# A change to a kernel

A Trainium2 kernel in raw Bass for eight cores. Each change is traced through the code before it is run; then its result is given, and at the end why.

## The inputs

From the reference program:

~~~python
kernel_name = 'mk_seq_postln_d1_jaxref_2048_bb01e1'
def setup_inputs(seed: int = 0):
    np.random.seed(seed)
    _w = jnp.asarray
    def _L0_attn_setup():
        import jax, jax.numpy as jnp
        import numpy as np
        D_MODEL = 2048
        N_HEADS = 16
        HEAD_DIM = D_MODEL // N_HEADS
        WINDOW = 256
        G = 16
        LN_EPS = 1e-05
        def _sparse_mask(T, dtype=jnp.float32):
            i = jnp.arange(T)[:, None]
            j = jnp.arange(T)[None, :]
            band = (j <= i) & (j >= i - WINDOW + 1)
            neg = jnp.array(-jnp.inf, dtype)
            mask = jnp.full((G + T, G + T), neg, dtype)
            mask = mask.at[:G, :].set(0.0)
            mask = mask.at[:, :G].set(0.0)
            mask = mask.at[G:, G:].set(jnp.where(band, jnp.array(0.0, dtype), neg))
            return mask
        key = jax.random.key(seed)
        ks = jax.random.split(key, 6)
        B, T, D = (2, 2048, D_MODEL)
        s = 1.0 / np.sqrt(D)
        return {'x': jax.random.normal(ks[0], (B, T, D), jnp.float32), 'global_tokens': jax.random.normal(ks[1], (1, G, D), jnp.float32) * 0.02, 'ln_scale': jnp.ones((D,), jnp.float32), 'ln_bias': jnp.zeros((D,), jnp.float32), 'Wq': jax.random.normal(ks[2], (D, D), jnp.float32) * s, 'Wk': jax.random.normal(ks[3], (D, D), jnp.float32) * s, 'Wv': jax.random.normal(ks[4], (D, D), jnp.float32) * s, 'Wo': jax.random.normal(ks[5], (D, D), jnp.float32) * s}
    _L0_attn_in = _L0_attn_setup()
    def _L0_ffn_setup():
        import jax, jax.numpy as jnp
        import numpy as np
        DIM = 2048
        HID = 5632
        ZERO_POINT = 128.0
        def _qlinear(x, wq, scale):
            W = (wq.astype(jnp.float32) - ZERO_POINT) * scale[:, None]
            return jnp.einsum('bsd,hd->bsh', x, W)
        key = jax.random.key(seed)
        ks = jax.random.split(key, 7)
        B, S = (4, 2048)
        sg = jax.random.uniform(ks[1], (HID,)) * (0.02 / np.sqrt(DIM)) + 0.0001
        su = jax.random.uniform(ks[3], (HID,)) * (0.02 / np.sqrt(DIM)) + 0.0001
        sd = jax.random.uniform(ks[5], (DIM,)) * (0.02 / np.sqrt(HID)) + 0.0001
        return {'x': jax.random.normal(ks[0], (B, S, DIM), dtype=jnp.float32), 'wq_gate': jax.random.randint(ks[2], (HID, DIM), 0, 256, dtype=jnp.int32), 's_gate': sg, 'wq_up': jax.random.randint(ks[4], (HID, DIM), 0, 256, dtype=jnp.int32), 's_up': su, 'wq_down': jax.random.randint(ks[6], (DIM, HID), 0, 256, dtype=jnp.int32), 's_down': sd}
    _L0_ffn_in = _L0_ffn_setup()
    _d = {
        "L0_attn_x": _L0_attn_in["x"],
        "L0_attn_global_tokens": _L0_attn_in["global_tokens"],
        "L0_attn_ln_scale": _L0_attn_in["ln_scale"],
        "L0_attn_ln_bias": _L0_attn_in["ln_bias"],
        "L0_attn_Wq": _L0_attn_in["Wq"],
        "L0_attn_Wk": _L0_attn_in["Wk"],
        "L0_attn_Wv": _L0_attn_in["Wv"],
        "L0_attn_Wo": _L0_attn_in["Wo"],
        "L0_ffn_wq_gate": _L0_ffn_in["wq_gate"],
        "L0_ffn_s_gate": _L0_ffn_in["s_gate"],
        "L0_ffn_wq_up": _L0_ffn_in["wq_up"],
        "L0_ffn_s_up": _L0_ffn_in["s_up"],
        "L0_ffn_wq_down": _L0_ffn_in["wq_down"],
        "L0_ffn_s_down": _L0_ffn_in["s_down"],
    }
    _x0 = _d["L0_attn_x"]
    _d["L0_attn_x"] = jax.random.normal(jax.random.fold_in(jax.random.key(seed), 1), (8, 2048, 2048), dtype=_x0.dtype)
    del _x0
    return _d
~~~

## The kernel

This version passes the check below. Parts that the changes do not touch are left out, as marked.

~~~python
import numpy as np
import ml_dtypes
import concourse.bass as bass
import concourse.mybir as mybir
from concourse.bass_utils import run_bass_kernel_spmd
F32 = mybir.dt.float32
BF16 = mybir.dt.bfloat16
I32 = mybir.dt.int32
AX = mybir.AxisListType
AF = mybir.ActivationFunctionType
ALU = mybir.AluOpType
bfdt = ml_dtypes.bfloat16
D = 2048
T = 2048
NH = 16
HD = 128
G = 16
HID = 5632
NHB = HID // 128
NCK = NHB // 4
WIN = 256
NT = T // 128
NB = T // 512
ND = D // 128
EPS = 1e-5
QSCALE = float(HD) ** -0.5
NEG = -1.0e30
KB = 1024
SW = 400
class Sem:
    def __init__(self, nc, name):
        self.g = nc.semaphore(name)
        self.h = self.g.__enter__()
        self.n = 0
    @property
    def tok(self):
        return (self, self.n)
class Queues:
    def __init__(self, done):
        self.done = done
# ... lines 41 to 49 left out
    def op(self, who, fn, *toks, inc=True):
        need = self._need(who, toks)
        sem = self.done[who] if inc else None
        if sem is not None:
            sem.n += 1
        self.q[who].append((need, fn, sem, 1))
        return (sem, sem.n) if sem is not None else None
    def dma(self, who, sem, out, in_, *toks):
        need = self._need(who, toks)
        sem.n += 16
        self.q[who].append((need, lambda e: e.dma_start(out=out, in_=in_), sem, 16))
        return (sem, sem.n)
    def wait(self, who, *toks):
        self.q[who].append((self._need(who, toks), None, None, 0))
    def emit(self, blk):
        for who, put in (("pe", blk.tensor), ("dve", blk.vector), ("act", blk.scalar),
                         ("sp", blk.sync), ("pool", blk.gpsimd)):
            def body(e, items=self.q[who]):
                for need, fn, sem, k in items:
                    for s, n in need:
                        e.wait_ge(s.h, n)
                    if fn is not None:
                        ins = fn(e)
                        if sem is not None:
                            ins.then_inc(sem.h, k)
            put(body)
def build_nc():
    nc = bass.Bass("TRN2", target_bir_lowering=False)
    x_in = nc.dram_tensor("x", [T, D], F32, kind="ExternalInput").ap()
    g_in = nc.dram_tensor("g", [128, ND * G], F32, kind="ExternalInput").ap()
    lnw_in = nc.dram_tensor("lnw", [128, ND], F32, kind="ExternalInput").ap()
    lnb_in = nc.dram_tensor("lnb", [128, ND], F32, kind="ExternalInput").ap()
    wq_in = nc.dram_tensor("wq", [NH, 128, D], F32, kind="ExternalInput").ap()
    wk_in = nc.dram_tensor("wk", [NH, 128, D], F32, kind="ExternalInput").ap()
    wv_in = nc.dram_tensor("wv", [NH // 2, 128, ND * 256], F32, kind="ExternalInput").ap()
    wo_in = nc.dram_tensor("wo", [4, 128, ND * 512], F32, kind="ExternalInput").ap()
    wg_in = nc.dram_tensor("wg", [NHB, 128, D], I32, kind="ExternalInput").ap()
    wu_in = nc.dram_tensor("wu", [NHB, 128, D], I32, kind="ExternalInput").ap()
    wd_in = nc.dram_tensor("wd", [4, NCK, 128, 2048], I32, kind="ExternalInput").ap()
    sg_in = nc.dram_tensor("sgv", [128, NHB], F32, kind="ExternalInput").ap()
    su_in = nc.dram_tensor("suv", [128, NHB], F32, kind="ExternalInput").ap()
    sd_in = nc.dram_tensor("sdv", [128, D], F32, kind="ExternalInput").ap()
    id_in = nc.dram_tensor("ident", [128, 128], BF16, kind="ExternalInput").ap()
    mk_in = nc.dram_tensor("mask", [128, 256], F32, kind="ExternalInput").ap()
    out_dram = nc.dram_tensor("out", [T, D], F32, kind="ExternalOutput").ap()
    r2_dram = nc.dram_tensor("r2sp", [T, D], F32, kind="Internal").ap()
    ao_dram = nc.dram_tensor("aosp", [NH, 128, T], BF16, kind="Internal").ap()
    v2_dram = nc.dram_tensor("v2sp", [4, 8, 128, 512], F32, kind="Internal").ap()
    def sems(name, n):
        return [Sem(nc, "%s%d" % (name, i)) for i in range(n)]
    s_c = sems("s_c", 4)
    s_g = Sem(nc, "s_g")
    s_sd = Sem(nc, "s_sd")
    s_x = sems("s_x", 4)
    s_wqk = sems("s_wqk", 4)
# ... lines 105 to 122 stand in the diff
    def sba(name, cols, dt):
        return outer.enter_context(nc.sbuf_tensor(name, [128, cols], dt))
    ident = sba("identt", 128, BF16)
    lnw = sba("lnwt", ND, F32)
    lnb = sba("lnbt", ND, F32)
    sgt = sba("sgtt", NHB, F32)
    sut = sba("sutt", NHB, F32)
    epsv = sba("epsvt", 1, F32)
    smt = sba("smt", 8 * 32, F32)
    pb = [outer.enter_context(nc.psum_tensor("pb%d" % i, [128, 512], F32)) for i in range(8)]
    base = (nc.sbuf_base + 63) // 64 * 64
    def at(name, cols, dt, off):
        return nc.alloc_sbuf_tensor_at(name, [128, cols], dt, offset=base + off)
    X2, HM, GU, WD, TP, SD = 0, 64 * KB, 152 * KB, 176 * KB, 192 * KB, 196 * KB
    xnfm = at("xnfmt", ND * T, BF16, X2)
    xt = [at("xt%d" % i, D, F32, HM + 8 * KB * i) for i in range(4)]
    n1 = [at("n1t%d" % i, D, BF16, HM + 32 * KB + 4 * KB * i) for i in range(8)]
    wqk = [at("wqkt%d" % i, D, BF16, HM + 64 * KB + 4 * KB * i) for i in range(4)]
    wvt = at("wvt", ND * 256, BF16, WD + 8 * KB)
    qb = [at("qbt%d" % i, T, BF16, GU + (16 - 16 * i) * KB) for i in range(2)]
    kb = [at("kbt%d" % i, T, BF16, GU + (20 - 16 * i) * KB) for i in range(2)]
    vb = [at("vbt%d" % i, NT * 256, BF16, (WD, GU + 8 * KB)[i]) for i in range(2)]
    A0 = HM + 80 * KB
    sm = [at("smx%d" % i, SW, F32, A0 + 1600 * i) for i in range(3)]
    pt = [at("ptt%d" % i, 512, BF16, A0 + 4800 + 1024 * i) for i in range(3)]
    A1 = TP
    pn = [at("pnt%d" % i, 512, BF16, A1 + 1024 * i) for i in range(3)]
    aostg = [at("aostg%d" % i, 512, BF16, A1 + 3072 + 1024 * i) for i in range(2)]
    vg = [at("vgt%d" % i, 256, BF16, A1 + 5120 + 512 * i) for i in range(2)]
    kg = [at("kgt%d" % i, G, BF16, A1 + 6144 + 64 * i) for i in range(2)]
    rsum = [at("rsumt%d" % i, 4, F32, A1 + 6272 + 32 * i) for i in range(3)]
    mask = at("maskt", 256, F32, A1 + 6400)
    g_fm = at("g_fmt", ND * G, BF16, A1 + 7424)
# ... lines 156 to 171 stand in the diff
    def stat_slot(i):
        o = i * 32
        return dict(st=smt[:, o:o + 24], ag=smt[:, o + 24:o + 26], mean=smt[:, o + 24:o + 25],
                    var=smt[:, o + 25:o + 26], sq=smt[:, o + 26:o + 27],
                    rstd=smt[:, o + 27:o + 28], blk=lambda k: smt[:, o + 6 * k:o + 6 * k + 6])
    def rstd_of(sl, *toks):
        t1 = op("dve", lambda e: e.bn_aggr(sl["ag"], sl["st"]), *toks)
        t2 = op("act", lambda e: e.activation(sl["sq"], sl["var"], AF.Sqrt,
                                              bias=epsv[:, 0:1]), t1)
        return op("dve", lambda e: e.reciprocal(sl["rstd"], sl["sq"]), t2)
    def rstd_exp_ln(sl, *toks):
        t1 = op("dve", lambda e: e.bn_aggr(sl["ag"], sl["st"]), *toks)
        t2 = op("act", lambda e: e.activation(sl["sq"], sl["var"], AF.Ln, bias=epsv[:, 0:1]), t1,
                t_eps)
        return op("act", lambda e: e.activation(sl["rstd"], sl["sq"], AF.Exp, scale=-0.5), t2)
    t_id = dma("act", s_c[0], ident[:, :], id_in[:, :])
    dma("act", s_c[1], lnw[:, :], lnw_in[:, :])
    t_ln = dma("act", s_c[1], lnb[:, :], lnb_in[:, :])
    t_mask = dma("act", s_c[2], mask[:, :], mk_in[:, :])
# ... lines 191 to 193 left out
    t_x1 = {}
    t_n1 = {}
    t_n1free = {}
    t_wqk = {}
    t_wqkfree = {}
    t_wv = {}
    t_wvfree = {}
    def load_x1(tt):
        t_x1[tt] = dma("sp", s_x[tt % 4], xt[tt % 4][:, :], x_in[tt * 128:(tt + 1) * 128, :],
                       t_n1.get(tt - 4))
    def wslot(h, q):
        return 2 * (h % 2) + q
    def load_wqk(h, *toks):
        for q, src in ((0, wk_in), (1, wq_in)):
            s = wslot(h, q)
            t_wqk[(h, q)] = dma("pool", s_wqk[s], wqk[s][:, :], src[h],
                                t_wqkfree.get((h - 2, q)), *toks)
    def load_wv(j):
        t_wv[j] = dma("pool", s_wv, wvt[:, :], wv_in[j], t_wvfree.get(j - 1))
# ... lines 213 to 251 stand in the diff
                else:
# ... lines 253 to 274 stand in the diff
    t_v = {}
    t_vg = {}
    t_s = {}
    t_pv = {}
    npj = [0]
    def pj_bank():
        npj[0] += 1
        return (0, 1)[npj[0] % 2]
    def proj_kq(h, q, b):
        w = wqk[wslot(h, q)]
        bank = pj_bank()
        dst = (kb, qb)[q][h % 2]
        for dc in range(ND):
            t1 = op("pe", lambda e, dc=dc: e.matmul(
                pb[bank][:, :], w[:, dc * 128:(dc + 1) * 128],
                xnfm[:, dc * T + b * 512:dc * T + (b + 1) * 512],
                start=(dc == 0), stop=(dc == ND - 1)),
                t_wqk[(h, q)], *t_xn[b].values(), bfree.get(bank), inc=(dc == ND - 1))
            if dc < ND - 1:
                yield 2
        t_wqkfree[(h, q)] = t1
        bfree[bank] = t_kq[(h, q, b)] = op("act", lambda e: e.activation(
            dst[:, b * 512:(b + 1) * 512], pb[bank][:, :], AF.Copy,
            scale=QSCALE if q else 1.0), t1, t_s.get((h - 2, NT - 1)))
        yield 2
    def proj_kg(h):
        w = wqk[wslot(h, 0)]
        bank = pj_bank()
        def f(e):
            for dc in range(ND):
                ins = e.matmul(pb[bank][:, 0:G], w[:, dc * 128:(dc + 1) * 128],
                               g_fm[:, dc * G:(dc + 1) * G], start=(dc == 0), stop=(dc == ND - 1))
            return ins
        t1 = op("pe", f, t_wqk[(h, 0)], t_g, bfree.get(bank))
        bfree[bank] = t_kg[h] = op("act", lambda e: e.copy(kg[h % 2][:, :], pb[bank][:, 0:G]),
                                   t1, t_s.get((h - 2, NT - 1)))
        yield 2
    def proj_v(j, tt, who):
        bank = pj_bank()
        dst = vb[j % 2]
# ... lines 315 to 321 left out
        t_wvfree[j] = t1
        out = dst[:, tt * 256:(tt + 1) * 256]
        if who == "act":
            t2 = op("act", lambda e: e.copy(out, pb[bank][:, 0:256]), t1,
                    t_pv.get((2 * j - 3, NT - 1)))
        else:
            t2 = op("dve", lambda e: e.tensor_copy(out, pb[bank][:, 0:256]), t1,
                    t_pv.get((2 * j - 3, NT - 1)))
        bfree[bank] = t_v[(j, tt)] = t2
        yield 1
    def proj_vg(j):
        bank = pj_bank()
        def f(e):
            for dc in range(ND):
                ins = e.matmul(pb[bank][0:G, 0:256], g_fm[:, dc * G:(dc + 1) * G],
                               wvt[:, dc * 256:(dc + 1) * 256], start=(dc == 0), stop=(dc == ND - 1))
            return ins
        t1 = op("pe", f, t_wv[j], t_g, bfree.get(bank))
        t_wvfree[j] = t1
        bfree[bank] = t_vg[j] = op("dve", lambda e: e.tensor_copy(vg[j % 2][0:G, :], pb[bank][0:G, 0:256]),
                                   t1, t_zero, t_pv.get((2 * j - 3, NT - 1)))
        yield 16
# ... lines 344 to 347 left out
    t_ao = {}
# ... lines 349 to 353 left out
        lo, par, bank = lo_of(t), h % 2, 2 + u % 2
        def f(e):
            e.matmul(pb[bank][:, lo:384], qb[par][:, t * 128:(t + 1) * 128],
                     kb[par][:, (t - 2) * 128 + lo:(t + 1) * 128], start=True, stop=True)
            return e.matmul(pb[bank][:, 384:SW], qb[par][:, t * 128:(t + 1) * 128], kg[par][:, :],
                            start=True, stop=True)
        t1 = op("pe", f, t_kq[(h, 0, t // 4)], t_kq[(h, 1, t // 4)], t_kg[h], bfree.get(bank))
        t_s[(h, t)] = t1
# ... lines 362 to 368 left out
        t2 = op("dve", lambda e: e.tensor_tensor(edge, edge, mk, ALU.add), t1, t_mask)
        t3 = op("dve", lambda e: e.tensor_reduce(r[:, 0:1], pb[bank][:, lo:SW], AX.X, ALU.max,
                                                 negate=True), t2, t_exp.get(u - 3))
        bfree[bank] = t_exp[u] = op("act", lambda e: e.activation(
            s[:, lo:SW], pb[bank][:, lo:SW], AF.Exp, bias=r[:, 0:1], scale=1.0,
            accum_out=r[:, 1:2]), t3, t_p.get(u - 3))
# ... lines 375 to 378 left out
        t1 = op("dve", lambda e: e.reciprocal(r[:, 2:3], r[:, 1:2]), t_exp[u])
# ... lines 380 to 384 left out
        def f(e):
            for j in range(lo // 128, 4):
                ins = e.transpose(trb[k][:, j * 128:(j + 1) * 128],
                                  pn[u % 3][:, j * 128:(j + 1) * 128], ident[:, :])
            return ins
        t_t[u] = op("pe", f, t_p[u], bfree.get(k))
        bfree[k] = t_pt[u] = op("act", lambda e: e.copy(pt[u % 3][:, lo:512], trb[k][:, lo:512]),
                     t_t[u], t_pv.get(units[u - 3]) if u >= 3 else None)
# ... lines 393 to 396 left out
        def f(e):
            for c in range(lo // 128, 4):
                if c < 3:
                    kt = t - 2 + c
                    w = vb[j % 2][:, kt * 256 + o:kt * 256 + o + 128]
                else:
                    w = vg[j % 2][:, o:o + 128]
                ins = e.matmul(pb[k][:, (t % 4) * 128:(t % 4 + 1) * 128], w,
                               pt[u % 3][:, c * 128:(c + 1) * 128], start=(c == lo // 128), stop=(c == 3))
            return ins
        t_pv[(h, t)] = op("pe", f, t_pt[u], t_v[(j, t)], t_vg[j], bfree.get(k))
# ... lines 408 to 413 left out
    def draw(stream, weight):
        while weight > 0:
            w = next(stream, None)
            if w is None:
                return
            weight -= w
    def step(unit, stream, weight):
        u = None
        if unit is not None:
            units.append(unit)
            u = len(units) - 1
            u_scores(u)
            nstep[0] = u
        else:
            nstep[0] += 1
        n = nstep[0]
        if 0 <= n - 1 < len(units):
            u_norm(n - 1)
        draw(stream, weight / 3)
        if 0 <= n - 2 < len(units):
            u_trans(n - 2)
        draw(stream, weight / 3)
        if 0 <= n - 3 < len(units):
            u_pv(n - 3)
        draw(stream, weight / 3)
    nstep = [0]
    def chain(*gens):
        for g in gens:
            for w in g:
                yield w
    def weave(main, side, every):
        have = 0
        for w in main:
            have += w
            yield w
            if have >= every:
                have -= every
                x = next(side, None)
                if x is not None:
                    yield x
        for x in side:
            yield x
    def kq(h, b):
        return chain(proj_kq(h, 0, b), proj_kq(h, 1, b))
# ... lines 458 to 485 stand in the diff
        step((0, t), st, 24)
    draw(st, BIG)
    t_xt_done = t_n1[NT - 1]
    t_n1_done = t_n1free[NT - 1]
    t_wo = [None] * 4
    def load_wo(i):
        sl, ch = i // 4, i % 4
        c0 = ch * ND * 128
# ... lines 494 to 502 stand in the diff
        for b in range(NB):
            v = []
            if h == 2:
                v = [vt(1, range(4 * b, 4 * b + 4), "dve")]
            elif h % 2 == 0:
                v = [vt(j, range(8 + 2 * b, 10 + 2 * b), "dve")]
            elif j + 1 < NH // 2:
                v = [vt(j + 1, range(2 * b, 2 * b + 2), "dve")]
            head = [proj_kg(h)] if b == 0 else []
            if b == 0:
                gens = head + [kq(h, b)] + v
            else:
                gens = head + v + [kq(h, b)]
            if h == 2 and b == 0:
                gens.append(proj_vg(1))
            if h % 2 == 1 and j + 1 < NH // 2 and b == NB - 1:
                gens.append(proj_vg(j + 1))
            weight = 64 + (64 if h == 2 else 32 if v else 0)
# ... lines 521 to 528 stand in the diff
        if h % 2 == 0 and j + 1 < NH // 2:
            load_wv(j + 1)
# ... lines 531 to 625 stand in the diff
    t_h = {}
    sil_free = {}
    nsil = [0]
    def load_gu(p, hb, *toks):
        s = hb % 3
        dma("pool", s_gu[s], gut[s][0][:, :], wg_in[hb], t_attn[0], *toks)
        t_gul[(p, hb)] = dma("pool", s_gu[s], gut[s][1][:, :], wu_in[hb])
    def center(tile, *toks):
        return op("dve", lambda e: e.tensor_scalar(tile[:, :], tile[:, :], -128.0, None,
                                                   ALU.add), *toks)
# ... lines 636 to 641 stand in the diff
        for tc in range(2):
            banks = []
            for gu in range(2):
                bank = ngrp[0] % 6
                ngrp[0] += 1
                def f(e, gu=gu, bank=bank, tc=tc):
                    for dc in range(ND):
                        ins = e.matmul(pb[bank][:, :], w[gu][:, dc * 128:(dc + 1) * 128],
                                       xn2[p][:, dc * 1024 + tc * 512:dc * 1024 + tc * 512 + 512],
                                       start=(dc == 0), stop=(dc == ND - 1))
                    return ins
                t1 = op("pe", f, t_guw[(p, hb)], t_xn2[8 * p + 3], t_xn2[8 * p + 7],
                        bfree.get(bank))
                banks.append((bank, t1))
            s = nsil[0] % 2
            nsil[0] += 1
            (bg, tg), (bu, tu) = banks
            bfree[bg] = op("act", lambda e, bg=bg, s=s: e.activation(
                silt[s][:, :], pb[bg][:, :], AF.Silu, scale=sgt[:, hb:hb + 1]),
                tg, sil_free.get(s), t_sgu)
            hsl = hmid[:, hb * 1024 + tc * 512:hb * 1024 + (tc + 1) * 512]
            bfree[bu] = sil_free[s] = op("dve", lambda e, bu=bu, s=s, hsl=hsl: e.scalar_tensor_tensor(
                hsl, pb[bu][:, :], sut[:, hb:hb + 1], silt[s][:, :], ALU.mult, ALU.mult),
                tu, bfree[bg], t_sgu, t_wo_done if p == 0 else t_dn[(0, 4 * NCK - 1)])
        t_gu[(p, hb)] = t1
        t_h[p] = bfree[bu]
        if hb + 3 < NHB:
            load_gu(p, hb + 3, t1)
        if (p, hb + 2) in t_gul and (p, hb + 2) not in t_guw:
            center_gu(p, hb + 2)
    def gate_up(p, hook):
        for hb in range(NHB):
# ... lines 674 to 680 left out
    def load_wd(p, k, *toks):
        b = k % nwd(p)
        t_wdl[(p, k)] = dma("pool", s_wd[b], wdt[b][:, :], wd_in[k // NCK, k % NCK], *toks)
    def center_wd(p, k):
        t_wdw[(p, k)] = center(wdt[k % nwd(p)], t_wdl[(p, k)])
    def down_mm(p, k, ti, first, last, *toks):
        def f(e):
            for j in range(4):
                hb = (k % NCK) * 4 + j
                ins = e.matmul(pb[ti][:, :],
                               hmid[:, hb * 1024 + ti * 128:hb * 1024 + (ti + 1) * 128],
                               wdt[k % nwd(p)][:, j * 512:(j + 1) * 512],
                               start=(first and j == 0), stop=(last and j == 3))
            return ins
        return op("pe", f, t_wdw[(p, k)], *toks)
    def after_chunk(p, k, t1, tail_hook):
        t_dn[(p, k)] = t1
        n = nwd(p)
        if k + n < 4 * NCK:
            load_wd(p, k + n, t1)
        tail_hook(k)
        if k + 2 < 4 * NCK:
            center_wd(p, k + 2)
    t_v2s = {}
    nv = [0]
    def down_a(hook):
        for k in range(4 * NCK):
            e4, ck = k // NCK, k % NCK
            for ti in range(8):
# ... lines 710 to 720 stand in the diff
    t_lnld = {}
    t_lnst = {}
    def ln3_load(ti):
        s = ti % 2
        last = [t_v2s[(e, j)] for e in range(3, 4) for j in range(8)] if ti < 2 else []
        a = dma("sp", s_v2l[s], v2at[s][:, :].rearrange("p (e k) -> p e k", e=4),
                v2_dram[:, ti].rearrange("e p k -> p e k"),
                t_v2s[(0, ti)], t_v2s[(1, ti)], t_v2s[(2, ti)], t_v2s[(3, ti)],
                t_lnst.get(ti - 2), *last)
        b = dma("sp", s_r2l[s], r2at[s][:, :], r2_dram[ti * 128:(ti + 1) * 128, :],
                t_r2[ti], t_lnst.get(ti - 2))
        t_lnld[ti] = (a, b)
    def ln3_tile(ti):
        s = ti % 2
        sl = stat_slot(s)
        v = v2at[s]
        t1 = op("dve", lambda e: e.tensor_tensor(v[:, :], v[:, :], r2at[s][:, :], ALU.add),
                *t_lnld[ti])
        for e4 in range(4):
            t2 = op("dve", lambda e, e4=e4: e.bn_stats(sl["blk"](e4), v[:, e4 * 512:(e4 + 1) * 512]),
                    t1)
        t3 = rstd_of(sl, t2)
        t4 = op("dve", lambda e: e.tensor_scalar(v[:, :], v[:, :], sl["mean"], sl["rstd"],
                                                 ALU.subtract, ALU.mult), t3)
        t_lnst[ti] = dma("sp", s_out[s], out_dram[ti * 128:(ti + 1) * 128, :], v[:, :], t4)
    def down_b():
        t_res = {}
        for ti in range(8):
            t_res[ti] = dma("sp", s_r2b[ti], v2bt[ti][:, :],
# ... lines 750 to 773 stand in the diff
            for ti in range(8):
                t1 = down_mm(1, k, ti, ck == 0, ck == NCK - 1, t_h[1],
                             bfree.get(ti) if ck == 0 else None)
# ... lines 777 to 798 stand in the diff
            center_wd(0, 0)
            center_wd(0, 1)
    gate_up(0, hook_a)
    def hook_d(k):
        if k == 4 * NCK - 10:
            for hb in range(3):
                load_gu(1, hb, t_gu[(0, NHB - 1)])
        if k == 4 * NCK - 3:
            center_gu(1, 0)
            center_gu(1, 1)
    down_a(hook_d)
    ln3_load(0)
    ln3_load(1)
    def hook_b(hb):
        if hb >= 3 and hb % 5 == 3 and hb // 5 < 8:
            ti = hb // 5
# ... lines 815 to 817 left out
        if hb == NHB - 1:
# ... lines 819 to 821 left out
    for k in range(4, 10):
        load_wd(1, k, t_gu[(1, NHB - 1)])
# ... lines 824 to 826 left out
    Q.wait("sp", *[s.tok for s in s_out])
# ... lines 828 to 831 left out
def host_prepare(L0_attn_x, L0_attn_global_tokens, L0_attn_ln_scale, L0_attn_ln_bias,
# ... lines 833 to 839 left out
    lnw = ac(np.asarray(L0_attn_ln_scale, np.float32).reshape(ND, 128).T)
    lnb = ac(np.asarray(L0_attn_ln_bias, np.float32).reshape(ND, 128).T)
# ... lines 842 to 858 left out
    ident = np.eye(128, dtype=bfdt)
# ... lines 860 to 867 left out
    for core in range(8):
# ... lines 869 to 881 left out
~~~

## The check

Each version is built for the chip and then run in the instruction-level simulator with its race detector on. The run must end, and the outputs must be finite and agree with the reference within bounds. A version can fail by a data race, a semaphore race, a deadlock, NaN or inf, wrong values, a read of memory that it has not written, or a refusal by the build. The simulator fills memory that was never written with NaN and refuses most reads of bytes that still belong to an earlier tile.

## Change 1, to the kernel above

~~~diff
--- before.py
+++ after.py
@@ -105,18 +105,18 @@
     s_wv = Sem(nc, "s_wv")
     s_ao = sems("s_ao", 2)
     s_wos = sems("s_wos", 4)
-    s_aob = sems("s_aob", 3)
+    s_aob = sems("s_aob", 4)
     s_xr = sems("s_xr", 2)
     s_r2s = sems("s_r2s", 2)
     s_gu = sems("s_gu", 3)
     s_wd = sems("s_wd", 10)
-    s_v2s = sems("s_v2s", 3)
+    s_v2s = sems("s_v2s", 8)
     s_v2l = sems("s_v2l", 2)
     s_r2l = sems("s_r2l", 2)
     s_r2b = sems("s_r2b", 8)
     s_out = sems("s_out", 2)
     Q = Queues({"pe": Sem(nc, "s_pe"), "dve": Sem(nc, "s_dve"), "act": Sem(nc, "s_act"),
-                "sp": None, "pool": None})
+                "sp": None, "pool": Sem(nc, "s_pool")})
     op, dma = Q.op, Q.dma
     from contextlib import ExitStack
     outer = ExitStack()
@@ -156,16 +156,17 @@
     xn2 = [at("xn2t%d" % p, ND * 1024, BF16, X2 + 32 * KB * p) for p in range(2)]
     hmid = at("hmidt", NHB * 1024, BF16, HM)
     woT = at("woTt", 4 * ND * 512, BF16, HM)
-    aob = [at("aobt%d" % i, NH * 256, BF16, HM + 64 * KB + 8 * KB * i) for i in range(3)]
+    aob = [at("aobt%d" % i, NH * 256, BF16, o) for i, o in enumerate(
+        (HM + 64 * KB, HM + 72 * KB, X2 + 56 * KB, HM + 80 * KB))]
     gut = [(at("wgt%d" % i, D, BF16, GU + 8 * KB * i),
             at("wut%d" % i, D, BF16, GU + 8 * KB * i + 4 * KB)) for i in range(3)]
-    n2t = [at("n2t%d" % i, D, BF16, GU + 16 * KB + 4 * KB * i) for i in range(2)]
+    n2t = [at("n2t%d" % i, D, BF16, SD + 4 * KB * i) for i in range(2)]
     wdt = [at("wdt%d" % i, D, BF16, WD + 4 * KB * i) for i in range(4)]
     wdt += [at("wdx%d" % i, D, BF16, GU + 4 * KB * i) for i in range(6)]
     v1t = [at("v1t%d" % i, D, F32, WD + 8 * KB * i) for i in range(2)]
     silt = [at("silt%d" % i, 512, F32, TP + 2 * KB * i) for i in range(2)]
     sd_bc = at("sd_bct", D, F32, SD)
-    v2st = [at("v2st%d" % i, 512, F32, X2 + 2 * KB * i) for i in range(3)]
+    v2st = [at("v2st%d" % i, 512, F32, X2 + 2 * KB * i) for i in range(8)]
     v2at = [at("v2at%d" % i, D, F32, X2 + 8 * KB * i) for i in range(2)]
     r2at = [at("r2at%d" % i, D, F32, X2 + 16 * KB + 8 * KB * i) for i in range(2)]
     v2bt = [at("v2bt%d" % i, D, F32, X2 + 8 * KB * i) for i in range(8)]
@@ -213,39 +214,47 @@
     for tt in range(4):
         load_x1(tt)
     t_g = dma("pool", s_g, g_fm[:, :], g_in[:, :])
-    load_wqk(0, t_x1[1])
+    load_wqk(0, t_x1[2])
     load_wv(0)
     bfree = {}
-    def ln1_tile(tt):
-        x = xt[tt % 4]
+    t_rstd1 = {}
+    def ln1_stats(tt):
         sl = stat_slot(tt % 4)
         for e4 in range(4):
-            t1 = op("dve", lambda e, e4=e4: e.bn_stats(sl["blk"](e4), x[:, e4 * 512:(e4 + 1) * 512]),
-                    t_x1[tt])
-        t2 = rstd_exp_ln(sl, t1)
+            t1 = op("dve", lambda e, e4=e4: e.bn_stats(
+                sl["blk"](e4), xt[tt % 4][:, e4 * 512:(e4 + 1) * 512]), t_x1[tt])
+        t_rstd1[tt] = rstd_exp_ln(sl, t1)
+    def ln1_norm(tt):
+        sl = stat_slot(tt % 4)
         t_n1[tt] = op("dve", lambda e: e.tensor_scalar(
-            n1[tt % 8][:, :], x[:, :], sl["mean"], sl["rstd"], ALU.subtract, ALU.mult),
-            t2, t_n1free.get(tt - 8))
+            n1[tt % 8][:, :], xt[tt % 4][:, :], sl["mean"], sl["rstd"], ALU.subtract, ALU.mult),
+            t_rstd1[tt], t_n1free.get(tt - 8))
         if tt + 4 < NT:
             load_x1(tt + 4)
     t_xn = {}
-    trb = {k: pb[k][:, :].bitcast(BF16) for k in (4, 6, 7)}
-    def transpose_tile1(tt):
-        for g in range(4):
-            k = 6 + g % 2
+    trb = {k: pb[k][:, :].bitcast(BF16) for k in (2, 3, 4, 5, 6, 7)}
+    def transposed(tiles, banks):
+        n = len(tiles)
+        per = 4 // n
+        w = n * 128
+        for g in range(ND // per):
+            k, who = banks[g % len(banks)]
             def f(e, g=g, k=k):
-                for i in range(4):
-                    c = 4 * g + i
-                    ins = e.transpose(trb[k][:, i * 128:(i + 1) * 128],
-                                      n1[tt % 8][:, c * 128:(c + 1) * 128], ident[:, :])
+                for m in range(per):
+                    for i, tt in enumerate(tiles):
+                        c = g * per + m
+                        o = (m * n + i) * 128
+                        ins = e.transpose(trb[k][:, o:o + 128],
+                                          n1[tt % 8][:, c * 128:(c + 1) * 128], ident[:, :])
                 return ins
-            t1 = op("pe", f, t_id, t_n1[tt], bfree.get(k))
-            t_n1free[tt] = t1
-            for i in range(4):
-                c = 4 * g + i
-                dst = xnfm[:, c * T + tt * 128:c * T + (tt + 1) * 128]
-                src = trb[k][:, i * 128:(i + 1) * 128]
-                if k == 6:
+            t1 = op("pe", f, t_id, *[t_n1[tt] for tt in tiles], bfree.get(k))
+            for tt in tiles:
+                t_n1free[tt] = t1
+            for m in range(per):
+                c = g * per + m
+                dst = xnfm[:, c * T + tiles[0] * 128:c * T + tiles[0] * 128 + w]
+                src = trb[k][:, m * w:(m + 1) * w]
+                if who == "act":
                     t2 = op("act", lambda e, c=c, dst=dst, src=src: e.activation(
                         dst, src, AF.Identity, scale=lnw[:, c:c + 1], bias=lnb[:, c:c + 1]),
                         t1, t_ln)
@@ -253,22 +262,7 @@
                     t2 = op("dve", lambda e, c=c, dst=dst, src=src: e.tensor_scalar(
                         dst, src, lnw[:, c:c + 1], lnb[:, c:c + 1], ALU.mult, ALU.add), t1, t_ln)
             bfree[k] = t2
-            t_xn.setdefault(tt // 4, {})[k] = t2
-    def transpose_block(b):
-        for c in range(ND):
-            k = 6 + c % 2
-            def f(e, c=c, k=k):
-                for i in range(4):
-                    ins = e.transpose(trb[k][:, i * 128:(i + 1) * 128],
-                                      n1[(4 * b + i) % 8][:, c * 128:(c + 1) * 128], ident[:, :])
-                return ins
-            t1 = op("pe", f, t_id, t_n1[4 * b + 3], bfree.get(k))
-            for i in range(4):
-                t_n1free[4 * b + i] = t1
-            bfree[k] = op("act", lambda e, c=c, k=k: e.activation(
-                xnfm[:, c * T + b * 512:c * T + (b + 1) * 512], trb[k][:, 0:512], AF.Identity,
-                scale=lnw[:, c:c + 1], bias=lnb[:, c:c + 1]), t1, t_ln)
-            t_xn.setdefault(b, {})[k] = bfree[k]
+            t_xn.setdefault(tiles[0] // 4, {})[who] = t2
             yield 4
     t_kq = {}
     t_kg = {}
@@ -458,28 +452,56 @@
     def vt(j, tiles, who):
         return chain(*[proj_v(j, tt, who) for tt in tiles])
     BIG = 1 << 30
+    AA = ((6, "act"), (7, "act"))
+    AD = ((6, "act"), (7, "dve"))
+    def run(*gens):
+        draw(chain(*gens), BIG)
+    def ln1_next():
+        tt = lnq[0]
+        lnq[0] += 1
+        if tt + 1 < NT:
+            ln1_stats(tt + 1)
+        ln1_norm(tt)
+    lnq = [0]
+    ln1_stats(0)
     for tt in range(4):
-        ln1_tile(tt)
-        transpose_tile1(tt)
-    load_wqk(1, t_x1[5])
-    for tt in range(4, 8):
-        ln1_tile(tt)
-    draw(chain(proj_kg(0), kq(0, 0), proj_vg(0), vt(0, range(4), "act"), transpose_block(1)), BIG)
-    for tt in range(8, 12):
-        ln1_tile(tt)
-    st = weave(chain(kq(0, 1), vt(0, range(4, 8), "act"), proj_kg(1), kq(1, 0), kq(1, 1)),
-               transpose_block(2), 12)
-    draw(st, 64)
-    for t in range(8):
+        ln1_next()
+        run(transposed([tt], AA))
+    load_wqk(1, t_x1[6])
+    ln1_next()
+    run(proj_kg(0), kq(0, 0))
+    ln1_next()
+    run(proj_vg(0), vt(0, range(0, 2), "act"), transposed([4, 5], AD))
+    ln1_next()
+    run(vt(0, range(2, 4), "act"))
+    ln1_next()
+    run(transposed([6, 7], AD))
+    ln1_next()
+    run(kq(0, 1))
+    ln1_next()
+    st = weave(vt(0, range(4, 8), "act"), transposed([8, 9], AD), 8)
+    run(st)
+    ln1_next()
+    run(proj_kg(1), kq(1, 0))
+    ln1_next()
+    st = weave(kq(1, 1), transposed([10, 11], AD), 8)
+    for t in range(0, 4):
         step((0, t), st, 16)
-    draw(st, BIG)
-    for tt in range(12, 16):
-        ln1_tile(tt)
-    st = weave(chain(kq(0, 2), vt(0, range(8, 12), "act"), kq(1, 2)), transpose_block(3), 9)
-    draw(st, 96)
+    run(st)
+    ln1_next()
+    st = chain(kq(0, 2), vt(0, range(8, 12), "act"))
+    for t in range(4, 6):
+        step((0, t), st, 16)
+    ln1_next()
+    for t in range(6, 8):
+        step((0, t), st, 16)
+    run(weave(st, transposed([12, 13], AD), 8))
+    ln1_next()
+    ln1_next()
+    st = weave(kq(1, 2), transposed([14, 15], AD), 8)
     for t in range(8, 12):
-        step((0, t), st, 26)
-    draw(st, BIG)
+        step((0, t), st, 16)
+    run(st)
     st = chain(kq(0, 3), vt(0, range(12, 16), "act"), kq(1, 3))
     draw(st, 96)
     for t in range(12, 16):
@@ -494,9 +516,25 @@
         t_wo[sl] = dma("pool", s_wos[sl],
                        woT[:, sl * ND * 512 + c0:sl * ND * 512 + c0 + ND * 128],
                        wo_in[sl][:, c0:c0 + ND * 128], t_xt_done, t_n1_done)
+    load_wqk(2)
     load_wv(1)
-    load_wqk(2)
     load_wqk(3)
+    AOB = (0, 1, 2, 3, 0, 1, 3, 0)
+    t_aob = {}
+    t_aofree = {}
+    t_x = {}
+    t_r2 = {}
+    def load_aob(b):
+        t_aob[b] = dma("sp", s_aob[AOB[b]],
+                       aob[AOB[b]][:, :].rearrange("p (h k) -> p h k", h=NH),
+                       ao_dram[:, :, b * 256:(b + 1) * 256].rearrange("h p k -> p h k"),
+                       *[t_aofree[i] for i in range(b) if AOB[i] == AOB[b]], t_ao[4 * (NH - 1) + b // 2],
+                       (t_proj_done if b else t_wqkfree[(NH - 2, 1)]),
+                       *(t_attn if AOB[b] == 3 else ()))
+    def load_x(tt):
+        t_x[tt] = dma("sp", s_xr[tt % 2], v1t[tt % 2][:, :],
+                      x_in[tt * 128:(tt + 1) * 128, :], t_r2.get(tt - 2),
+                      t_wvfree[NH // 2 - 1], t_pv[(NH - 3, NT - 1)])
     order = iter([(h, t) for h in range(1, NH) for t in range(NT)])
     for h in range(2, NH):
         j = h // 2
@@ -521,8 +559,13 @@
             st = chain(*gens)
             i = (h - 2) * NB + b
             n = 5 if i % 4 == 1 and i < 48 else 4
+            draw(st, 12)
             for _ in range(n):
-                step(next(order), st, weight / n)
+                step(next(order), st, (weight - 12) / n)
+            if h == NH - 1 and b == 2:
+                load_aob(0)
+                load_x(0)
+                load_x(1)
             draw(st, BIG)
             if i % 3 == 2 and i // 3 < 16:
                 load_wo(i // 3)
@@ -531,95 +574,7 @@
         if h + 2 < NH:
             load_wqk(h + 2)
     t_proj_done = (Q.done["pe"], Q.done["pe"].n)
-    t_aob = {}
-    t_aofree = {}
-    t_x = {}
-    t_r2 = {}
-    t_n2 = {}
-    t_n2free = {}
-    t_xn2 = {}
-    def load_aob(b):
-        t_aob[b] = dma("sp", s_aob[b % 3],
-                       aob[b % 3][:, :].rearrange("p (h k) -> p h k", h=NH),
-                       ao_dram[:, :, b * 256:(b + 1) * 256].rearrange("h p k -> p h k"),
-                       t_aofree.get(b - 3), t_ao[4 * (NH - 1) + b // 2],
-                       t_proj_done if b else t_wqkfree[(NH - 2, 1)],
-                       *(t_attn if b == 2 else ()))
-    def load_x(tt):
-        t_x[tt] = dma("sp", s_xr[tt % 2], v1t[tt % 2][:, :],
-                      x_in[tt * 128:(tt + 1) * 128, :], t_r2.get(tt - 2),
-                      t_wvfree[NH // 2 - 1], t_pv[(NH - 3, NT - 1)])
-    trv = [trb[6], trb[7]]
-    def transpose_tile(tt):
-        p, tl = tt // 8, tt % 8
-        for b in range(4):
-            bank = 6 + b % 2
-            def f(e, b=b, bank=bank):
-                for k in range(4):
-                    c = 4 * b + k
-                    ins = e.transpose(trv[bank - 6][:, k * 128:(k + 1) * 128],
-                                      n2t[tt % 2][:, c * 128:(c + 1) * 128], ident[:, :])
-                return ins
-            t1 = op("pe", f, t_n2[tt], bfree.get(bank))
-            t_n2free[tt] = t1
-            dst = xn2[p][:, :].rearrange("p (c k) -> p c k", c=ND)
-            bfree[bank] = t_xn2[tt] = op(
-                "act", lambda e, b=b, bank=bank: e.copy(
-                    dst[:, 4 * b:4 * b + 4, tl * 128:(tl + 1) * 128],
-                    trv[bank - 6][:, 0:512].rearrange("p (c k) -> p c k", c=4)), t1)
-    def wo_tile(tt):
-        b, half = tt // 2, tt % 2
-        sl = stat_slot(tt % 2)
-        v1 = v1t[tt % 2]
-        for e4 in range(4):
-            bank = e4 % (2 if tt == 0 else 4)
-            for hc in range(NH):
-                t1 = op("pe", lambda e, e4=e4, bank=bank, hc=hc: e.matmul(
-                    pb[bank][:, :],
-                    aob[b % 3][:, hc * 256 + half * 128:hc * 256 + half * 128 + 128],
-                    woT[:, (e4 * ND + hc) * 512:(e4 * ND + hc + 1) * 512],
-                    start=(hc == 0), stop=(hc == NH - 1)),
-                    t_aob[b], t_wo[e4], bfree.get(bank), inc=(hc == NH - 1))
-                yield 2
-            part = v1[:, e4 * 512:(e4 + 1) * 512]
-            t2 = op("dve", lambda e, part=part, bank=bank: e.scalar_tensor_tensor(
-                part, part, 2.0, pb[bank][:, :], ALU.mult, ALU.add), t1, t_x[tt])
-            bfree[bank] = t2
-            t3 = op("dve", lambda e, part=part, e4=e4: e.bn_stats(sl["blk"](e4), part), t2)
-            if e4 == 2 and tt > 0:
-                transpose_tile(tt - 1)
-        if half == 1:
-            t_aofree[b] = t1
-            if b + 3 < 8:
-                load_aob(b + 3)
-        t4 = rstd_of(sl, t3)
-        n2 = n2t[tt % 2]
-        t_n2[tt] = op("dve", lambda e: e.tensor_scalar(
-            n2[:, :], v1[:, :], sl["mean"], sl["rstd"], ALU.subtract, ALU.mult),
-            t4, t_n2free.get(tt - 2), t_s[(NH - 2, NT - 1)])
-        t5 = op("dve", lambda e: e.tensor_scalar(
-            v1[:, :], v1[:, :], sl["mean"], sl["rstd"], ALU.subtract, ALU.mult), t_n2[tt])
-        t_r2[tt] = dma("sp", s_r2s[tt % 2], r2_dram[tt * 128:(tt + 1) * 128, :], v1[:, :], t5)
-        if tt + 2 < NT:
-            load_x(tt + 2)
-    load_x(0)
-    load_x(1)
-    load_aob(0)
-    st = wo_tile(0)
-    for u in order:
-        step(u, st, 18)
-    for _ in range(3):
-        step(None, st, 18)
-    t_attn = [(Q.done[w], Q.done[w].n) for w in ("pe", "dve", "act")]
-    load_aob(1)
-    load_aob(2)
-    t_sd = dma("sp", s_sd, sd_bc[:, :], sd_in[:, :], *t_attn)
-    draw(st, BIG)
-    for tt in range(1, NT):
-        draw(wo_tile(tt), BIG)
-    t_wo_done = (Q.done["pe"], Q.done["pe"].n)
-    dma("sp", s_c[3], sgt[:, :], sg_in[:, :])
-    t_sgu = dma("sp", s_c[3], sut[:, :], su_in[:, :])
+    t_sd = [None]
     t_gul = {}
     t_guw = {}
     t_gu = {}
@@ -636,6 +591,81 @@
     def center_gu(p, hb):
         center(gut[hb % 3][0], t_gul[(p, hb)])
         t_guw[(p, hb)] = center(gut[hb % 3][1])
+    t_n2 = {}
+    t_n2free = {}
+    t_xn2 = {}
+    trv = [trb[6], trb[7]]
+    def transpose_quarter(tt, b):
+        p, tl = tt // 8, tt % 8
+        bank = 6 + b % 2
+        def f(e):
+            for k in range(4):
+                c = 4 * b + k
+                ins = e.transpose(trv[bank - 6][:, k * 128:(k + 1) * 128],
+                                  n2t[tt % 2][:, c * 128:(c + 1) * 128], ident[:, :])
+            return ins
+        t1 = op("pe", f, t_n2[tt], bfree.get(bank))
+        t_n2free[tt] = t1
+        dst = xn2[p][:, :].rearrange("p (c k) -> p c k", c=ND)
+        bfree[bank] = t_xn2[tt] = op("act", lambda e: e.copy(
+            dst[:, 4 * b:4 * b + 4, tl * 128:(tl + 1) * 128],
+            trv[bank - 6][:, 0:512].rearrange("p (c k) -> p c k", c=4)), t1)
+    def wo_tile(tt):
+        b, half = tt // 2, tt % 2
+        sl = stat_slot(tt % 2)
+        v1 = v1t[tt % 2]
+        for e4 in range(4):
+            bank = e4 % (2 if tt == 0 else 4)
+            for hc in range(NH):
+                t1 = op("pe", lambda e, e4=e4, bank=bank, hc=hc: e.matmul(
+                    pb[bank][:, :],
+                    aob[AOB[b]][:, hc * 256 + half * 128:hc * 256 + half * 128 + 128],
+                    woT[:, (e4 * ND + hc) * 512:(e4 * ND + hc + 1) * 512],
+                    start=(hc == 0), stop=(hc == NH - 1)),
+                    t_aob[b], t_wo[e4], bfree.get(bank), inc=(hc == NH - 1))
+                yield 2
+            part = v1[:, e4 * 512:(e4 + 1) * 512]
+            t2 = op("dve", lambda e, part=part, bank=bank: e.scalar_tensor_tensor(
+                part, part, 2.0, pb[bank][:, :], ALU.mult, ALU.add), t1, t_x[tt])
+            bfree[bank] = t2
+            t3 = op("dve", lambda e, part=part, e4=e4: e.bn_stats(sl["blk"](e4), part), t2)
+            if e4 in (1, 2) and tt > 0:
+                transpose_quarter(tt - 1, 2 * e4 - 2)
+                transpose_quarter(tt - 1, 2 * e4 - 1)
+        if half == 1:
+            t_aofree[b] = t1
+            if b != 2 and b + 3 + (b < 2) < 8:
+                load_aob(b + 3 + (b < 2))
+        t4 = rstd_of(sl, t3)
+        n2 = n2t[tt % 2]
+        t_n2[tt] = op("dve", lambda e: e.tensor_scalar(
+            n2[:, :], v1[:, :], sl["mean"], sl["rstd"], ALU.subtract, ALU.mult),
+            t4, t_n2free.get(tt - 2), *t_attn, *t_ao_done)
+        t5 = op("dve", lambda e: e.tensor_scalar(
+            v1[:, :], v1[:, :], sl["mean"], sl["rstd"], ALU.subtract, ALU.mult), t_n2[tt])
+        t_r2[tt] = dma("sp", s_r2s[tt % 2], r2_dram[tt * 128:(tt + 1) * 128, :], v1[:, :], t5)
+        if tt + 2 < NT:
+            load_x(tt + 2)
+    load_aob(1)
+    load_aob(2)
+    st = wo_tile(0)
+    for u in order:
+        step(u, st, 18)
+    for _ in range(3):
+        step(None, st, 18)
+    t_attn = [(Q.done[w], Q.done[w].n) for w in ("pe", "dve", "act")]
+    t_ao_done = [t_ao[4 * NH - 2], t_ao[4 * NH - 1]]
+    load_aob(3)
+    draw(st, BIG)
+    for hb in range(3):
+        load_gu(0, hb)
+    for tt in range(1, NT):
+        draw(wo_tile(tt), BIG)
+        if 9 <= tt < 12:
+            center_gu(0, tt - 9)
+    t_wo_done = (Q.done["pe"], Q.done["pe"].n)
+    dma("sp", s_c[3], sgt[:, :], sg_in[:, :])
+    t_sgu = dma("sp", s_c[3], sut[:, :], su_in[:, :])
     ngrp = [0]
     def gate_up_block(p, hb):
         w = gut[hb % 3]
@@ -710,11 +740,11 @@
                 t1 = down_mm(0, k, ti, ck == 0, ck == NCK - 1, t_h[0],
                              bfree.get(ti) if ck == 0 else None)
                 if ck == NCK - 1:
-                    s = nv[0] % 3
+                    s = nv[0] % 8
                     nv[0] += 1
                     bfree[ti] = op("dve", lambda e, s=s, ti=ti, e4=e4: e.tensor_tensor(
                         v2st[s][:, :], pb[ti][:, :], sd_bc[:, e4 * 512:(e4 + 1) * 512], ALU.mult),
-                        t1, t_sd, t_gu[(0, NHB - 1)], s_v2s[s].tok)
+                        t1, t_sd[0], t_gu[(0, NHB - 1)], s_v2s[s].tok)
                     t_v2s[(e4, ti)] = dma("sp", s_v2s[s], v2_dram[e4, ti], v2st[s][:, :],
                                           bfree[ti])
             after_chunk(0, k, t1, hook)
@@ -750,24 +780,32 @@
                             r2_dram[(8 + ti) * 128:(9 + ti) * 128, :],
                             t_r2[8 + ti], t_gu[(1, NHB - 1)], t_lnst[6], t_lnst[7])
         t_st = {}
+        t_add = {}
         def evac(e4, ti, t1):
             s = ti % 2
             vs = v2bt[ti][:, e4 * 512:(e4 + 1) * 512]
-            sl = stat_slot(ti)
             bfree[ti] = op("dve", lambda e: e.tensor_tensor(
                 silt[s][:, :], pb[ti][:, :], sd_bc[:, e4 * 512:(e4 + 1) * 512], ALU.mult),
                 t1, sil_free.get(s))
-            t2 = op("dve", lambda e: e.tensor_tensor(vs, vs, silt[s][:, :], ALU.add),
-                    bfree[ti], t_res[ti])
-            sil_free[s] = t2
-            t_st[ti] = op("dve", lambda e: e.bn_stats(sl["blk"](e4), vs), t2)
+            who = "pool" if e4 < 3 else "dve"
+            t_add[ti] = sil_free[s] = op(who, lambda e: e.tensor_tensor(vs, vs, silt[s][:, :], ALU.add),
+                                         bfree[ti], t_res[ti])
+        def stats(e4, ti):
+            sl = stat_slot(ti)
+            t_st[ti] = op("dve", lambda e: e.bn_stats(
+                sl["blk"](e4), v2bt[ti][:, e4 * 512:(e4 + 1) * 512]), t_add[ti])
         def finish_tile(ti):
             sl = stat_slot(ti)
             v = v2bt[ti]
             t3 = rstd_of(sl, t_st[ti])
-            t4 = op("dve", lambda e: e.tensor_scalar(v[:, :], v[:, :], sl["mean"], sl["rstd"],
-                                                     ALU.subtract, ALU.mult), t3)
-            dma("sp", s_out[ti % 2], out_dram[(8 + ti) * 128:(9 + ti) * 128, :], v[:, :], t4)
+            n = 4 if ti == 7 else 1
+            w = D // n
+            for q in range(n):
+                part = v[:, q * w:(q + 1) * w]
+                t4 = op("dve", lambda e, part=part: e.tensor_scalar(
+                    part, part, sl["mean"], sl["rstd"], ALU.subtract, ALU.mult), t3)
+                dma(("sp", "act")[q % 2], s_out[(ti + q) % 2],
+                    out_dram[(8 + ti) * 128:(9 + ti) * 128, q * w:(q + 1) * w], part, t4)
         none = lambda k: None
         for k in range(3 * NCK + 1):
             e4, ck = k // NCK, k % NCK
@@ -777,22 +815,24 @@
                 if ck == NCK - 1:
                     evac(e4, ti, t1)
             after_chunk(1, k, t1, none)
+            if ck == 1 and e4 > 0:
+                for ti in range(8):
+                    stats(e4 - 1, ti)
+        for ti in range(8):
+            stats(2, ti)
         for k in range(3 * NCK + 3, 4 * NCK):
             center_wd(1, k)
         for ti in range(8):
             for k in range(3 * NCK + 1, 4 * NCK):
                 t1 = down_mm(1, k, ti, False, k == 4 * NCK - 1)
             evac(3, ti, t1)
+            stats(3, ti)
             finish_tile(ti)
-    load_gu(0, 0)
-    load_gu(0, 1)
-    center_gu(0, 0)
-    center_gu(0, 1)
     def hook_a(hb):
         if hb == 1:
-            transpose_tile(NT - 1)
-            load_gu(0, 2, t_n2free[NT - 1], t_n2free[NT - 2])
-            center_gu(0, 2)
+            for b in range(4):
+                transpose_quarter(NT - 1, b)
+            t_sd[0] = dma("sp", s_sd, sd_bc[:, :], sd_in[:, :], t_n2free[NT - 1], t_n2free[NT - 2])
         if hb == NHB - 1:
             for k in range(4):
                 load_wd(0, k, t_r2[NT - 1], t_r2[NT - 2])
~~~

### Trace

1. The diff, in order:
   - `s_aob` goes from 3 to 4, `s_v2s` from 3 to 8, and `pool` gains a done semaphore.
   - `aob` gets four addresses, `n2t` moves to SD, and `v2st` gets 8 slots.
   - LN1 is split into `ln1_stats` and `ln1_norm`. `transposed` replaces two transpose functions (banks 6 and 7). A new head-0 schedule follows.
   - The order of `load_wqk(2)` and `load_wv(1)` is swapped.
   - `AOB`, `load_aob` and `load_x` are defined earlier. `draw(st, 12)` comes before the steps. `load_aob(0)`, `load_x(0)` and `load_x(1)` are issued at h=15, b=2.
   - `transpose_quarter` runs at e4 1 and 2. `load_gu` and `center_gu` run during the output projection. `t_sd` moves to `hook_a(1)`.
   - `down_b` adds on pool, delays its stats, and splits the last tile's output over two queues.

2. LN1 buffers. Call n of `ln1_next` does stats(n+1), then norm(n). At n=0 stats(1) reads x tile 1, already requested. At n=7 stats(8) reads tile 8, requested by norm(4). `load_x1(tt + 4)` waits `t_n1[tt]`, the last DVE reader of that slot. Stat slot tt%4 returns after four tiles. ACT's writes to it wait a `bn_aggr` queued behind the old norm.

3. Could `t_n1free.get(tt - 8)` be None for tt≥8? The calls are 0-3 with their own transposes, then 4, 5, [4,5], 6, 7, [6,7], 8, 9, [8,9], 10, 11, [10,11], 12, 13, [12,13], 14, 15, [14,15]. Norm 8 finds free[0], norm 12 finds free[4], norm 15 finds free[7]. Each pair is normalised before it is transposed, and there are 16 calls in all. It is never None.

4. `transposed` indices. One tile: per=4, w=128, 4 groups. Two tiles: per=2, w=256, 8 groups. Offset `(m * n + i) * 128` matches source `m * w`, and the destination columns of tiles tt and tt+1 are adjacent. The last group of a pair, g=7, has c=14 and 15. Each bank has one evacuating engine, and `bfree[k]` is its last copy. `t_xn[b]` is keyed by engine: block 0 has only "act", later blocks both, and the last token of each covers that engine's earlier ones. kq(0,1) follows [6,7], kq(0,2) follows [10,11], and kq(0,3) follows [14,15]. `proj_v`'s wait lines are left out.

5. Do the head-0 steps outrun their projections? Steps 0-3 need block 0, steps 4-7 block 1, steps 8-11 block 2. Blocks 1 and 2 of K, Q and V are drained by `run` before those steps. `t_x1[6]` exists after norm(2), before `load_wqk(1, ...)`.

6. `draw(st, 12)` issues projections earlier, and `.get` silently drops a missing wait. For h=3, 17 steps precede (4+5+4+4), so `t_s[(1, 15)]`, index 15, exists. `proj_v(2, 0)` needs `t_pv[(1, 15)]`. It starts after 2+64=66 of weight; 12 are drawn first and 21 per step, so it begins in the third step. The PV of index 15 is made in the second step (n=18). For h=5 the count is 51 steps, so index 47 already has its PV at n=50. Later h has at least that lead. The wait is present.

7. Early loads at h=15, b=2 (i=54): 55·4+12=232 steps, scores up to (15,7), PV up to (15,4), so group 60 is complete; the lines that store `t_ao` are left out. aob[0] covers wqk slots 0 and 1, whose last reader is `t_wqkfree[(14, 1)]`. v1t[0] covers vb[0], last read by (13,15). v1t[1] covers wvt, and V for j=7 ended in h=14. Both are waited. `load_aob(2)` needs group 61: after 236 steps PV has reached (15,8), so it exists.

8. Is `t_attn` used before it is bound? `wo_tile(0)` names it after its 64th yield. Four units remain plus three empty steps: 7 steps of 9 yields make 63. The 64th yield is taken in `draw(st, BIG)`, after `t_attn` and `t_ao_done` are set. It holds by one yield, plus the resume.

9. aob slots follow (0,1,2,3,0,1,3,0). Releases: b=0 loads 4, b=1 loads 5, b=2 none, b=3 loads 6, b=4 loads 7, b≥5 none. Each load waits every earlier user of its slot, and all of those are set. Slot 2 (X2+56..64 KB) overlaps xnfm, waited through `t_proj_done`, and xn2[1]. The first writes to xn2[1] follow PE transposes of tile 8, long after PE read aob for tiles 4 and 5. Slot 3 (HM+80 KB) overlaps `sm` and `pt`, closed by `t_attn`. hmid waits `t_wo_done`.

10. n2t[0] at SD = A1+4096 overlaps aostg[1], vg, kg, rsum, mask and g_fm (ending at A1+7936). Its write waits all three engines plus both last `t_ao` DMAs. n2t[1] ends at SD+8 KB, where sd_bc also ends, so there is no growth. `t_sd[0]` is loaded after tile 15's four transposes, waits `t_n2free`, and is set long before `down_a` reads it.

11. gut now loads before tile 1 of the output projection. It overlaps qb, kb and vb[1], all read by PE, and waits `t_attn[0]`; n2t has left that area. Hb 0, 1 and 2 are centred at tt 9, 10, 11; at hb=0 the `not in t_guw` test skips 2, and hb=1 centres 3.

12. v2st: e4·8+ti mod 8 = ti, with one semaphore each and values 16, 32, 48, 64. The slots span X2..16 KB inside xn2[0], guarded by `t_gu[(0, NHB - 1)]`. `ln3_load(0)` and `(1)` wait all eight last stores.

13. Pool add: its operands are all SBUF fp32, so the Trainium skill's ban on PSUM for GpSimd (GPSIMD Engine Reference) is respected. It waits DVE's product and `t_res`, and silt reuse waits the pool token. stats(e4-1) runs at k=12 and 23 and stats(2) after the loop, each before `t_add` is replaced. DVE therefore waits pool before `finish_tile` rewrites the row in place.

14. Tile 7 sends quarters on sp, act, sp, act with s_out[1], [0], [1], [0]. Could the unordered increments satisfy a partial wait? Only the final `Q.wait` reads them in this phase, at the full totals. `ln3`'s waits were finished through `t_lnst[6]` and `[7]` before v2bt loaded.

15. Deadlock: every token passed was made earlier in program order, and each queue is in order, so no cycle can form.

16. No fault was found. The riskiest new access is n2t[0] over the attention scratch, closed by `*t_attn, *t_ao_done`. The next is V for j+1 in step 6. Some doubt stays with the left-out lines of `_need`, `proj_v` and `u_pv`. The forecast is a pass.

Verdict before the run: it passes the check (chance of passing: 88 in 100).

### Result

The version passed the check.

## Why change 1 passed

A near version failed with a data race:

~~~text
RaceCondition: Single-core race (core 0)
WRITE(n2t0_100) without proper synchronization with prior op READ(aostg1_77) that updates s_ao1 to 512, but this WRITE only waited on s_ao1 >= 496. The prior op is SDMA packets on HWDGE queue of SP (qSPDynamicHW) engines 0,1,2,3,4,5,6,7,8,9,10,11,12,13,14,15 (#83 on engine 0).
Prior Instruction I-25338 :  SP DMACopy out=[dt.bfloat16@aosp_set+3933696:[[2048, 128], [1, 512]]] in=[dt.bfloat16@aostg1_77_set:[[512, 128], [1, 512]]] queue=qSPDynamicHW mode=Copy oob_is_err=True cce_op=AluOpType.bypass single_packet=False ant_dge_precooked=True  update:S[s_ao1]+=16
[cut]
~~~

From that version to this one (the hunks that bear on the fault; 6 others are left out):

~~~diff
--- before.py
+++ after.py
@@ -633,11 +635,11 @@
         if half == 1:
             t_aofree[b] = t1
-            if b + 3 < 8:
-                load_aob(b + 3)
+            if b != 2 and b + 3 + (b < 2) < 8:
+                load_aob(b + 3 + (b < 2))
         t4 = rstd_of(sl, t3)
         n2 = n2t[tt % 2]
         t_n2[tt] = op("dve", lambda e: e.tensor_scalar(
             n2[:, :], v1[:, :], sl["mean"], sl["rstd"], ALU.subtract, ALU.mult),
-            t4, t_n2free.get(tt - 2), *t_attn)
+            t4, t_n2free.get(tt - 2), *t_attn, *t_ao_done)
         t5 = op("dve", lambda e: e.tensor_scalar(
             v1[:, :], v1[:, :], sl["mean"], sl["rstd"], ALU.subtract, ALU.mult), t_n2[tt])
@@ -652,5 +655,6 @@
         step(None, st, 18)
     t_attn = [(Q.done[w], Q.done[w].n) for w in ("pe", "dve", "act")]
-    load_aob(2)
+    t_ao_done = [t_ao[4 * NH - 2], t_ao[4 * NH - 1]]
+    load_aob(3)
     draw(st, BIG)
     for hb in range(3):
~~~

The weak place is `n2t`, moved by change 1 to `SD + 4 * KB * i`. SD is 196 KB and A1 is 192 KB, so `n2t[0]` starts at A1+4096, where `aostg[1]` starts. DVE's first write there must follow the last DMA that reads `aostg[1]`.

The engine counts in `*t_attn` do not show that. They cover PE, DVE and ACT, not SDMA reads. The message names this pair: WRITE(n2t0_100) against READ(aostg1_77), which takes `s_ao1` to 512, while the write had waited only for 496. Sixty-four head groups over two semaphores make 32 DMAs of 16, or 512. The 496 is one DMA short, likely inherited from the reuse wait of the last fill of `aostg[1]`, whose lines are left out.

The passing version binds `t_ao_done = [t_ao[4 * NH - 2], t_ao[4 * NH - 1]]` and adds `*t_ao_done` to the n2 write. The original kernel had `n2t` at `GU + 16 * KB`, clear of `aostg`.

The race comes from the message. The Trainium skill's DMA page gives the same rule: only the full completion count shows that a DMA has finished. The race was seen in the simulator; its effect on a chip is not run.

The trace in hindsight. The forecast was right, and step 10 decided it: it lists `aostg[1]` under `n2t[0]` and closes it with both last `t_ao` DMAs.

Step 4 is false in "Each bank has one evacuating engine". Under `AA` bank 7 goes to ACT for tiles 0-3, and under `AD` to DVE; `bfree[7]` carries the handover.

Step 6 is false in "21 per step". Each third of 7 draws four yields of 2, so 24 are taken: 36, then 60 after two steps. V still starts in the third step.

Steps 4, 6, 7 and 16 touched left-out lines of `proj_v`, `t_ao`, `_need` and `u_pv`. The pass settles those doubts for the simulator's check only.

To carry over. When a buffer is moved over a staging tile that a DMA reads, check that its first write waits, directly or through another engine's wait, for that DMA's last full semaphore count; counts of the compute engines, such as `*t_attn` here, do not by themselves cover the read.
